# A change to a kernel

A Trainium2 kernel in Tile for eight cores. Each change is traced through the code before it is run; then its result is given, and at the end why.

## The inputs

From the reference program:

~~~python
kernel_name = 'mk_vit_tower_d1_tok_img1024_r4_9f3988'
~~~

The reference program's inputs, by name, type and shape, before any split over the cores:

~~~text
x: bfloat16 [4, 512, 256, 4]
L0_tok_weight: bfloat16 [256, 4]
L0_tok_weighted_sum: bfloat16 [256, 256]
L0_attn_W_qkv: bfloat16 [256, 768]
L0_attn_b_qkv: bfloat16 [768]
L0_attn_W_proj: bfloat16 [256, 256]
L0_attn_b_proj: bfloat16 [256]
L0_ffn_Wr: bfloat16 [256, 8]
L0_ffn_br: bfloat16 [8]
L0_ffn_W1: bfloat16 [8, 256, 1024]
L0_ffn_b1: bfloat16 [8, 1024]
L0_ffn_W2: bfloat16 [8, 1024, 256]
L0_ffn_b2: bfloat16 [8, 256]
~~~

## The kernel

This version passes the check below.

~~~python
import contextlib
import numpy as np
import ml_dtypes
from concourse import mybir
import concourse.bass as bass
from concourse.kernels.custom_comms import mesh
from concourse.libnrt import PhysicalAddress, get_dma_mask_from_physical, logical_to_physical_core_id
F = mybir.dt.float32
B = mybir.dt.bfloat16
I32 = mybir.dt.int32
AF = mybir.ActivationFunctionType
OP = mybir.AluOpType
AX = mybir.AxisListType
GROUPS = [list(range(8))]
BF = ml_dtypes.bfloat16
def input_shard_spec():
    return {"x": (("core_a", "core_b"), None, None, None)}
def _slopes():
    s = np.array([2.0 ** (-0.5 * (i + 1)) for i in range(16)], np.float32)
    return s.astype(BF).astype(np.float32)
def _constants():
    sl = _slopes()
    iloc = np.arange(256, dtype=np.float32)
    qc = np.zeros((2, 128, 4, 256), np.float32)
    kc = np.zeros((128, 4, 512), np.float32)
    for h in range(16):
        t, r = h // 4, 32 * (h % 4)
        for par in range(2):
            qc[par, r + 16, t, 128:] = sl[h]
            qc[par, r + 17, t, 128:] = -iloc[128:]
            qc[par, r + 18, t, :] = par * sl[h]
            qc[par, r + 19, t, :] = -iloc * par
        kc[r + 16, t, 0:128] = iloc[:128]
        kc[r + 17, t, 0:128] = sl[h]
        kc[r + 18, t, 256:] = iloc - 256
        kc[r + 19, t, 256:] = sl[h]
    p = np.arange(128)
    tri = np.minimum(p[None, :] - p[:, None], 0).astype(np.float32)
    slopes = np.array([2.0 ** (-0.5 * (i + 1)) for i in range(16)])
    decay = np.exp(slopes[None, :, None] * np.minimum(p[:, None, None] - p[None, None, :], 0)).astype(np.float32)
    eye = np.eye(128, dtype=np.float32)
    upper = (p[:, None] < p[None, :]).astype(np.float32)
    iota1 = np.broadcast_to(np.arange(1, 257, dtype=np.float32), (128, 256))
    misc = np.concatenate([eye, tri, upper, iota1], axis=1)
    pmask = np.zeros((8, 128, 8), np.float32)
    for r in range(8):
        pmask[r, :, :r] = 1.0
    return qc, kc, decay, misc, pmask
def kernel(tc, ins, outs):
    nc = tc.nc
    qc_np, kc_np, se_np, misc_np, pmask_np = _constants()
    qc_d = nc.inline_tensor(qc_np.astype(BF), name="c_qc")
    kc_d = nc.inline_tensor(kc_np.astype(BF), name="c_kc")
    se_d = nc.inline_tensor(se_np.astype(BF), name="c_se")
    misc_d = nc.inline_tensor(misc_np.astype(BF), name="c_misc")
    pmask_d = nc.inline_tensor(pmask_np, name="c_pmask")
    xin = ins["x"][:, :, :, :].rearrange("b t i d -> (b t) (i d)")
    with (
        tc.tile_pool(name="sb", bufs=1) as sb,
        tc.tile_pool(name="wk", bufs=2) as wk,
        nc.allow_non_contiguous_dma(reason="small bias vectors"),
        contextlib.ExitStack() as phase,
    ):
        pbig = phase.enter_context(tc.tile_pool(name="pbig", bufs=2, space=bass.MemoryType.PSUM))
        psm = phase.enter_context(tc.tile_pool(name="psm", bufs=2, space=bass.MemoryType.PSUM))
        pacc = phase.enter_context(tc.tile_pool(name="pacc", bufs=2, space=bass.MemoryType.PSUM))
        def big(shape, dt=F):
            return pbig.tile(shape, dt, name="big", tag="big")
        def sm(shape, dt=F):
            return psm.tile(shape, dt, name="sm", tag="sm")
        def acc(shape, dt=F):
            return pacc.tile(shape, dt, name="acc", tag="acc")
        ET = mybir.EngineType
        pid = nc.sync.partition_id()
        half = pid % 2
        identt = sb.tile([128, 128], B, name="identt")
        wsb = sb.tile([128, 2, 256], B, name="wsb")
        wsm = sb.tile([128, 2, 4], B, name="wsm")
        xs = [sb.tile([128, 2, 1024], B, name=f"x{hf}") for hf in range(2)]
        wqkv = sb.tile([128, 2, 768], B, name="wqkv")
        qc = sb.tile([128, 4, 256], B, name="qc")
        kc = sb.tile([128, 4, 512], B, name="kc")
        decay = sb.tile([128, 16, 128], B, name="decay")
        misc = sb.tile([128, 640], B, name="misc")
        bv = sb.tile([128, 2], B, name="bv")
        wproj = sb.tile([128, 2, 256], B, name="wproj")
        bproj = sb.tile([1, 256], B, name="bproj")
        bpc = sb.tile([128, 2], B, name="bpc")
        br = sb.tile([128, 8], B, name="br")
        wr = sb.tile([128, 2, 8], B, name="wr")
        pmask = sb.tile([128, 8], F, name="pmask")
        b1p = sb.tile([128, 1024], B, name="b1p")
        b1T = sb.tile([128, 8, 8], F, name="b1T")
        b2p = sb.tile([8, 256], B, name="b2p")
        w1 = [sb.tile([128, 2, 1024], B, name=f"w1_{e}") for e in range(8)]
        w2 = [sb.tile([128, 8, 256], B, name=f"w2_{e}") for e in range(8)]
        bqkv = ins["L0_attn_b_qkv"]
        junk = sb.tile([128, 512], B, name="junk")
        brow = sb.tile([1, 2, 16, 32], B, name="brow")
        quarter = sb.tile([1, 2], B, name="quarter")
        nc.vector.memset(junk[:], 0.0)
        nc.vector.memset(brow[:], 0.0)
        nc.vector.memset(quarter[:, 0:1], 0.25)
        nc.vector.memset(quarter[:, 1:2], 1.0)
        oT = sb.tile([128, 2, 768], B, name="oT")
        SW = sb.tile([128, 2, 768], B, name="SW")
        nc.vector.memset(b1p[:], 0.0)
        nc.vector.memset(SW[:], 0.0)
        every = [sb.tile([128, 8, 256], B, name=f"every{t}") for t in range(2)]
        wqk = sb.tile([128, 2, 2, 16, 32], B, name="wqk")
        nc.gpsimd.memset(wqk[:], 0.0)
        with tc.manual_schedule(engines={ET.SP}):
            nc.scalar.dma_start(out=identt[:], in_=misc_d[:, 0:128])
            nc.scalar.dma_start(out=wsb[:], in_=ins["L0_tok_weighted_sum"][:, :].rearrange("(b p) i -> p b i", p=128))
            nc.scalar.dma_start(out=wsm[:], in_=ins["L0_tok_weight"][:, :].rearrange("(b p) d -> p b d", p=128))
            for t in range(2):
                nc.sync.dma_start(out=xs[0][:, t, :], in_=xin[bass.ds(half * 256 + t * 128, 128), :])
            nc.sync.dma_start(out=xs[1][:], in_=xin[bass.ds((1 - half) * 256, 256), :].rearrange("(t p) f -> p t f", p=128))
            nc.scalar.dma_start(out=wqkv[:], in_=ins["L0_attn_W_qkv"][:, :].rearrange("(b p) f -> p b f", p=128))
            nc.sync.dma_start(out=qc[:], in_=qc_d[bass.ds(half, 1), :, :, :].rearrange("o p t q -> p (o t) q"))
            nc.scalar.dma_start(out=brow[:, :, :, 0:16], in_=bqkv[0:512].rearrange("(o w h d) -> o w h d", o=1, w=2, d=16))
            nc.sync.dma_start(out=kc[:], in_=kc_d[:, :, :])
            nc.sync.dma_start(out=bv[:], in_=bqkv[512:768].rearrange("(b p) -> p b", p=128))
            nc.sync.dma_start(out=decay[:], in_=se_d[:, :, :])
            nc.sync.dma_start(out=misc[:, 128:640], in_=misc_d[:, 128:640])
            nc.sync.dma_start(out=wproj[:], in_=ins["L0_attn_W_proj"][:, :].rearrange("(b p) f -> p b f", p=128))
            nc.sync.dma_start(out=bproj[:], in_=ins["L0_attn_b_proj"][:].rearrange("(o c) -> o c", o=1))
            nc.sync.dma_start(out=bpc[:], in_=ins["L0_attn_b_proj"][:].rearrange("(b p) -> p b", p=128))
            nc.sync.dma_start(out=br[:], in_=ins["L0_ffn_br"][:].partition_broadcast(128))
            nc.sync.dma_start(out=wr[:], in_=ins["L0_ffn_Wr"][:, :].rearrange("(b p) e -> p b e", p=128))
            nc.sync.dma_start(out=pmask[:], in_=pmask_d[bass.ds(pid, 1), :, :].rearrange("o p r -> (o p) r"))
            nc.sync.dma_start(out=b1p[0:8, :], in_=ins["L0_ffn_b1"][:, :])
            nc.sync.dma_start(out=b2p[:], in_=ins["L0_ffn_b2"][:, :])
            for e in range(8):
                nc.sync.dma_start(out=w1[e][:], in_=ins["L0_ffn_W1"][e, :, :].rearrange("(k p) h -> p k h", p=128))
                nc.sync.dma_start(out=w2[e][:], in_=ins["L0_ffn_W2"][e, :, :].rearrange("(k p) h -> p k h", p=128))
        ident = identt[:]
        upper = misc[:, 256:384]
        iota1 = misc[:, 384:640]
        dg = sb.tile([128, 2, 4, 128], B, name="dg")
        wsmf = sb.tile([128, 2, 4], F, name="wsmf")
        wt_hi = sb.tile([128, 2, 4, 256], B, name="wt_hi")
        va = sb.tile([128, 4, 16, 17], B, name="va")
        mhalf = sb.tile([128, 2], F, name="mhalf")
        bqkf = sb.tile([128, 2, 4], F, name="bqkf")
        hnT = sb.tile([128, 2, 512], B, name="hnT")
        hres = sb.tile([128, 2, 256], F, name="hres")
        qa = sb.tile([128, 4, 256], B, name="qa")
        ka = sb.tile([128, 4, 512], B, name="ka")
        wflat = wqk[:].rearrange("p c w h d -> p c w (h d)")
        wbb = sb.tile([128, 2, 128], B, name="wbb")
        ones = sb.tile([128, 128], B, name="ones")
        avg = sb.tile([128, 128], B, name="avg")
        wrc = sb.tile([128, 2, 8], F, name="wrc")
        wrs = sb.tile([128, 2, 2, 8], B, name="wrs")
        wpT = sb.tile([128, 2, 256], B, name="wpT")
        wpr = sb.tile([128, 2, 8], F, name="wpr")
        wprs = sb.tile([128, 2, 2, 8], B, name="wprs")
        wts_ = sb.tile([128, 2, 2, 4, 8], B, name="wts_")
        wtr = sb.tile([128, 2, 4, 8], F, name="wtr")
        wtrs = sb.tile([128, 2, 2, 4, 8], B, name="wtrs")
        lres = sb.tile([128, 2, 8], F, name="lres")
        def token_weights(ib, ob, ps):
            nc.tensor.matmul(ps, wsb[:, ob, ib * 128:(ib + 1) * 128], dg[:, ob], start=True, stop=True)
            return wt_hi[:, ib, :, ob * 128:(ob + 1) * 128]
        xT = {}
        def turn_x(hf, t, copy):
            xp = (sm if hf == 0 else acc)([128, 8, 128], B)
            for ib in range(2):
                for d in range(4):
                    src = xs[hf][:, t, :].rearrange("p (b i d) -> p b i d", b=2, d=4)[:, ib, :, d]
                    nc.tensor.transpose(xp[:, ib * 4 + d, :], src, ident)
            xT[hf, t] = sb.tile([128, 8, 128], B, name=f"xT{hf}{t}")
            copy(xT[hf, t][:], xp[:])
        hps, hns, pads = {}, {}, {}
        stat = {}
        def tokens(hf, t, pool, c0=0, c1=8):
            if c0 == 0:
                if hf == 1:
                    pads[t] = pool([128, 512])
                    hps[hf, t] = pads[t][:, 0:256]
                else:
                    hps[hf, t] = pool([128, 256])
            hp = hps[hf, t]
            for c in range(c0, c1):
                nc.tensor.matmul(hp[:], xT[hf, t][:, c, :], wt_hi[:, c // 4, c % 4, :], start=(c == 0), stop=(c == 7), skip_group_check=True)
        def moments(hf, t):
            hp = hps[hf, t]
            st = wk.tile([128, 6], F, name="st")
            mv = wk.tile([128, 2], F, name="mv")
            rstd = wk.tile([128, 1], F, name="rstd")
            nc.vector.bn_stats(st[:], hp[:])
            nc.vector.bn_aggr(mv[:], st[:])
            nc.vector.tensor_scalar(rstd[:], mv[:, 1:2], 1e-5, None, op0=OP.add)
            nc.gpsimd.tensor_tensor(rstd[:], rstd[:], mhalf[:, 0:1], op=OP.pow)
            stat[hf, t] = mv, rstd
        def moments1():
            st = wk.tile([128, 2, 6], F, name="st1")
            mv = wk.tile([128, 2, 2], F, name="mv1")
            rstd = wk.tile([128, 2], F, name="rstd1")
            for t in range(2):
                nc.vector.bn_stats(st[:, t, :], hps[1, t][:])
            yield
            for t in range(2):
                nc.vector.bn_aggr(mv[:, t, :], st[:, t, :])
            yield
            nc.vector.tensor_scalar(rstd[:], mv[:, :, 1], 1e-5, None, op0=OP.add)
            nc.gpsimd.tensor_tensor(rstd[:], rstd[:], mhalf[:, 0:2], op=OP.pow)
            for t in range(2):
                stat[1, t] = mv[:, t, :], rstd[:, t:t + 1]
            yield
        def normal(hf, t):
            hp, (mv, rstd) = hps[hf, t], stat[hf, t]
            hn = wk.tile([128, 256], B, name="hn")
            nc.vector.tensor_scalar(hn[:], hp[:], mv[:, 0:1], rstd[:], op0=OP.subtract, op1=OP.mult)
            hns[hf, t] = hn
        def turn_h(hf, t):
            tp = (big if hf == 0 else sm)([128, 2, 128], B)
            for cb in range(2):
                nc.tensor.transpose(tp[:, cb, :], hns[hf, t][:, cb * 128:(cb + 1) * 128], ident)
            c0 = hf * 256 + t * 128
            nc.vector.tensor_copy(hnT[:, :, c0:c0 + 128], tp[:])
        def queries(t, pool=sm):
            ps = pool([128, 256])
            for cb in range(2):
                nc.tensor.matmul(ps[:], wflat[:, cb, 0, t * 128:(t + 1) * 128], hnT[:, cb, 0:256], start=(cb == 0), stop=(cb == 1))
            nc.vector.scalar_tensor_tensor(qa[:, t, :], ps[:], bqkf[:, 0, t:t + 1], qc[:, t, :], op0=OP.add, op1=OP.add)
        def keys(hf, t, pool=sm):
            ps = pool([128, 256])
            cs = slice(hf * 256, hf * 256 + 256)
            for cb in range(2):
                nc.tensor.matmul(ps[:], wflat[:, cb, 1, t * 128:(t + 1) * 128], hnT[:, cb, cs], start=(cb == 0), stop=(cb == 1))
            nc.vector.scalar_tensor_tensor(ka[:, t, cs], ps[:], bqkf[:, 1, t:t + 1], kc[:, t, cs], op0=OP.add, op1=OP.add)
        def values(hf, copy):
            ps = sm([128, 2, 256])
            for t in range(2):
                for cb in range(2):
                    c0 = hf * 256 + t * 128
                    nc.tensor.matmul(ps[:, t, :], hnT[:, cb, c0:c0 + 128], wqkv[:, cb, 512:768], start=(cb == 0), stop=(cb == 1))
            copy(va[:, hf * 2:hf * 2 + 2, :, 0:16], ps[:].rearrange("p t (h d) -> p t h d", d=16))
        pv, pw = [], []
        pts = {}
        def router_weights():
            ps = sm([128, 8])
            for cb in range(2):
                nc.tensor.matmul(ps[:], avg[:], wr[:, cb, :], start=(cb == 0), stop=(cb == 1))
            for cb in range(2):
                nc.vector.tensor_tensor(wrc[:, cb, :], wr[:, cb, :], ps[:], op=OP.subtract)
            nc.vector.tensor_copy(wrs[:, :, 0, :], wrc[:])
            nc.vector.tensor_tensor(wrs[:, :, 1, :], wrc[:], wrs[:, :, 0, :], op=OP.subtract)
            tp = sm([128, 2, 256], B)
            for a in range(2):
                for b in range(2):
                    nc.tensor.transpose(tp[:, b, a * 128:(a + 1) * 128], wproj[:, a, b * 128:(b + 1) * 128], ident)
            nc.vector.tensor_copy(wpT[:], tp[:])
        def expert_bias():
            ps = sm([128, 8, 8])
            for hb in range(8):
                nc.tensor.matmul(ps[:, hb, :], b1p[0:8, hb * 128:(hb + 1) * 128], identt[0:8, 0:8], start=True, stop=True)
            nc.vector.tensor_copy(b1T[:], ps[:])
        def output_bias():
            ps = sm([128, 256])
            for cb in range(2):
                nc.tensor.matmul(ps[:], bv[:, cb:cb + 1].to_broadcast([128, 128]), wproj[:, cb, :], start=(cb == 0), stop=False)
            nc.tensor.matmul(ps[:], ones[0:1, :], bproj[:], start=False, stop=True)
            nc.vector.tensor_copy(obias[:], ps[:])
        def residual_fold():
            wt = wk.tile([128, 2, 4, 8], F, name="wt")
            nc.vector.tensor_tensor(wt[:], wsm[:].unsqueeze(3).to_broadcast([128, 2, 4, 8]), wrc[:].unsqueeze(2).to_broadcast([128, 2, 4, 8]), op=OP.mult)
            nc.vector.tensor_copy(wts_[:, :, 0], wt[:])
            nc.vector.tensor_tensor(wts_[:, :, 1], wt[:], wts_[:, :, 0], op=OP.subtract)
        def folds():
            p1 = big([128, 2, 8])
            p2 = sm([128, 2, 4, 8])
            for a in range(2):
                for b in range(2):
                    for i in range(2):
                        nc.tensor.matmul(p1[:, a, :], wpT[:, b, a * 128:(a + 1) * 128], wrs[:, b, i, :], start=(b == 0 and i == 0), stop=(b == 1 and i == 1))
            for ib in range(2):
                for ob in range(2):
                    for i in range(2):
                        nc.tensor.matmul(p2[:, ib], wsb[:, ob, ib * 128:(ib + 1) * 128], wts_[:, ob, i], start=(ob == 0 and i == 0), stop=(ob == 1 and i == 1))
            nc.vector.tensor_copy(wpr[:], p1[:])
            nc.vector.tensor_copy(wtr[:], p2[:])
            nc.vector.tensor_copy(wprs[:, :, 0, :], wpr[:])
            nc.vector.tensor_copy(wtrs[:, 0], wtr[:])
            nc.vector.tensor_tensor(wprs[:, :, 1, :], wpr[:], wprs[:, :, 0, :], op=OP.subtract)
            nc.vector.tensor_tensor(wtrs[:, 1], wtr[:], wtrs[:, 0], op=OP.subtract)
        rl = []
        def residual_logits(q):
            if q == 0:
                rl.append(big([128, 2, 8]))
            ps = rl[0]
            for c in range(8):
                for i in range(2):
                    nc.tensor.matmul(ps[:, q, :], xT[0, q][:, c, :], wtrs[:, i, c // 4, c % 4, :], start=(c == 0 and i == 0), stop=False)
            for i in range(2):
                for cb in range(2):
                    nc.tensor.matmul(ps[:, q, :], bv[:, cb:cb + 1].to_broadcast([128, 128]), wprs[:, cb, i, :], start=False, stop=False)
                    nc.tensor.matmul(ps[:, q, :], bpc[:, cb:cb + 1].to_broadcast([128, 128]), wrs[:, cb, i, :], start=False, stop=(i == 1 and cb == 1))
            if q == 1:
                nc.vector.tensor_copy(lres[:], ps[:])
        def stay1(n):
            for i in range(n):
                nc.tensor.matmul(pads[i % 2][:, 256:512], junk[:, 0:128], junk[:, 0:256], start=False, stop=False, skip_group_check=True)
        def stay(n):
            for i in range(n):
                nc.tensor.matmul(pw[i % 2][:, 272:512], junk[:, 0:128], junk[:, 0:240], start=False, stop=False, skip_group_check=True)
        def scores(hf, pair):
            t, g = pair // 2, (pair % 2) * 2
            pt = sb.tile([128, 2, 2, 256], B, name=f"pt{hf}{pair}", tag="pt", bufs=9)
            ps = big([128, 2, 2, 256])
            for k in range(2):
                for a in range(2):
                    r = 32 * (g + a)
                    nc.tensor.matmul(ps[:, a, k, :], ka[r:r + 32, t, (hf * 2 + k) * 128:(hf * 2 + k + 1) * 128], qa[r:r + 32, t, :], start=True, stop=True, tile_position=(r, 0))
            nc.scalar.activation(pt[:], ps[:], AF.Exp)
            pts[hf, pair] = pt
        def fade(pair):
                pt = pts[0, pair]
                dgl = pt[:].rearrange("p a k (s q) -> p a (k s) q", q=128)[:, :, 0::3, :]
                nc.gpsimd.tensor_tensor(dgl, dgl, decay[:, pair * 2:pair * 2 + 2, :].unsqueeze(2).to_broadcast([128, 2, 2, 128]), op=OP.mult)
        def weighted(hf, pair):
            pt = pts[hf, pair]
            for a in range(2):
                h = pair * 2 + a
                for q in range(2):
                    for k in range(2):
                        if len(pv) < 2:
                            pw.append(acc([128, 512]))
                            pv.append(pw[-1][:, 0:272].rearrange("p (h d) -> p h d", d=17))
                        nc.tensor.matmul(pv[q][:, h, :], pt[:, a, k, q * 128:(q + 1) * 128], va[:, hf * 2 + k, h, :], start=(hf == 0 and h == 0 and k == 0), stop=(hf == 1 and k == 1), skip_group_check=True)
        h2 = sb.tile([128, 2, 256], F, name="h2")
        xnb = sb.tile([128, 2, 256], B, name="xnb")
        st2 = sb.tile([128, 2, 6], F, name="st2")
        mv2 = sb.tile([128, 2, 2], F, name="mv2")
        rstd2 = sb.tile([128, 2], F, name="rstd2")
        lg = sb.tile([128, 2, 8], F, name="lg")
        lgc = sb.tile([128, 2, 8], F, name="lgc")
        rs = sb.tile([128, 2, 16], F, name="rs")
        y = sb.tile([128, 2, 256], B, name="y")
        yT = [sb.tile([128, 2, 128], B, name=f"yT{cb}") for cb in range(2)]
        obias = sb.tile([128, 256], F, name="obias")
        hhi = sb.tile([128, 2, 256], B, name="hhi")
        hlo = sb.tile([128, 2, 256], B, name="hlo")
        nmean = sb.tile([128, 2], F, name="nmean")
        nbias = sb.tile([128, 2], F, name="nbias")
        okm = sb.tile([128, 32], F, name="okm")
        okc = sb.tile([128, 1], F, name="okc")
        okb = sb.tile([128, 1], B, name="okb")
        bad = sb.tile([1, 4], I32, name="bad")
        lp = pp = okp = None
        def split_residual():
            nc.gpsimd.tensor_tensor(hres[:], hres[:], obias[:].unsqueeze(1).to_broadcast([128, 2, 256]), op=OP.add)
            nc.gpsimd.tensor_copy(hhi[:], hres[:])
            nc.gpsimd.tensor_tensor(hlo[:], hres[:], hhi[:], op=OP.subtract)
        def normalise(h0, h1):
            for q in range(2):
                nc.vector.reciprocal(rs[:, q, h0:h1], pv[q][:, h0:h1, 16])
            for q in range(2):
                nc.vector.tensor_tensor(y[:, q, h0 * 16:h1 * 16].rearrange("p (h d) -> p h d", d=16), pv[q][:, h0:h1, 0:16], rs[:, q, h0:h1].unsqueeze(2).to_broadcast([128, h1 - h0, 16]), op=OP.mult)
        def turn_y(cb, copy):
            tp = big([128, 2, 128], B)
            for q in range(2):
                nc.tensor.transpose(tp[:, q, :], y[:, q, cb * 128:(cb + 1) * 128], ident)
            copy(yT[cb][:], tp[:])
        def carry():
            for q in range(2):
                for i, part in enumerate((hhi, hlo)):
                    nc.tensor.matmul(pp[:, q, :], ident, part[:, q, :], start=(q == 0 and i == 0), stop=False, skip_group_check=True)
        def project(cb):
            for q in range(2):
                nc.tensor.matmul(pp[:, q, :], yT[cb][:, q, :], wproj[:, cb, :], start=False, stop=(cb == 1), skip_group_check=True)
            for q in range(2):
                for i in range(2):
                    nc.tensor.matmul(lp[:, q, :], yT[cb][:, q, :], wprs[:, cb, i, :], start=(cb == 0 and q == 0 and i == 0), stop=(cb == 1 and i == 1), skip_group_check=True)
        def check():
            yield nc.vector.tensor_scalar(okm[:], rs[:].rearrange("p q h -> p (q h)"), 1e-15, None, op0=OP.is_ge)
            yield nc.vector.scalar_tensor_tensor(okm[:], rs[:].rearrange("p q h -> p (q h)"), 1e15, okm[:], op0=OP.is_le, op1=OP.mult, accum_out=okc[:])
            yield nc.vector.tensor_copy(okb[:], okc[:])
            nc.tensor.matmul(okp, ones[:], okb[:], start=False, stop=True, skip_group_check=True)
            yield nc.vector.tensor_scalar(bad[:, 0:1], lp[0:1, 2, 0:1], 4095.5, None, op0=OP.is_lt)
        def moments2(ok):
            for q in range(2):
                nc.vector.bn_stats(st2[:, q, :], pp[:, q, :])
            nc.scalar.copy(h2[:], pp[:])
            if ok:
                next(ok)
            nc.vector.bn_aggr(mv2[:, 0, :], st2[:, 0, :])
            nc.vector.bn_aggr(mv2[:, 1, :], st2[:, 1, :])
            nc.vector.tensor_scalar(rstd2[:], mv2[:, :, 1], 1e-5, None, op0=OP.add)
            nc.gpsimd.tensor_tensor(rstd2[:], rstd2[:], mhalf[:, 0:2], op=OP.pow)
            nc.vector.tensor_scalar(nmean[:], mv2[:, :, 0], -1.0, None, op0=OP.mult)
            if ok:
                residual_logits(1)
            nc.vector.tensor_tensor(lgc[:], lp[:, 0:2, :], lres[:], op=OP.add)
        def spin(n, pool=big):
            wu = pool([128, 512])
            for i in range(n):
                nc.tensor.matmul(wu[:, 0:128], junk[:, 0:128], junk[:, 0:128], start=True, stop=True)
        def halves(out, in_):
            nc.scalar.copy(out[:, 0:4, :], in_[:, 0:4, :])
            nc.vector.tensor_copy(out[:, 4:8, :], in_[:, 4:8, :])
        with tc.manual_schedule(engines={ET.PE, ET.DVE, ET.Activation, ET.Pool}):
            wu = big([128, 512])
            for i in range(9):
                nc.tensor.matmul(wu[:], junk[:, 0:128], junk[:], start=True, stop=True)
            nc.gpsimd.memset(mhalf[:], -0.5)
            nc.vector.tensor_copy(wsmf[:], wsm[:])
            for ob in range(2):
                for d in range(4):
                    if ob == 1 and d >= 2:
                        nc.gpsimd.tensor_scalar(dg[:, ob, d, :], ident, wsmf[:, ob, d:d + 1], 0.0, op0=OP.mult, op1=OP.add)
                    else:
                        nc.vector.tensor_scalar(dg[:, ob, d, :], ident, wsmf[:, ob, d:d + 1], None, op0=OP.mult)
            for ob in range(2):
                for ib in range(2):
                    ps = (big, acc)[ob]([128, 512])
                    hi = token_weights(ib, ob, ps[:])
                    (nc.scalar.copy if ib == 0 else nc.vector.tensor_copy)(hi, ps[:])
            turn_x(0, 0, halves)
            turn_x(0, 1, halves)
            spin(6)
            nc.gpsimd.memset(va[:, :, :, 16:17], 1.0)
            for cb in range(2):
                nc.gpsimd.tensor_scalar(wqk[:, cb, 0, :, 0:16], wqkv[:, cb, 0:256].rearrange("p (h d) -> p h d", d=16), 0.25, 0.0, op0=OP.mult, op1=OP.add)
                nc.gpsimd.tensor_copy(wqk[:, cb, 1, :, 0:16], wqkv[:, cb, 256:512].rearrange("p (h d) -> p h d", d=16))
            nc.gpsimd.memset(ones[:], 1.0)
            nc.gpsimd.memset(oT[:], 0.0)
            tokens(0, 0, sm)
            moments(0, 0)
            tokens(0, 1, sm)
            moments(0, 1)
            turn_x(1, 0, nc.scalar.copy)
            bp = big([128, 2, 4])
            for w_ in range(2):
                for t in range(4):
                    nc.tensor.matmul(bp[:, w_, t:t + 1], brow[:, w_, t * 4:(t + 1) * 4, :], quarter[:, w_:w_ + 1], start=True, stop=True)
            nc.scalar.copy(bqkf[:], bp[:])
            turn_x(1, 1, nc.scalar.copy)
            normal(0, 0)
            normal(0, 1)
            for t in range(2):
                nc.scalar.copy(hres[:, t, :], hps[0, t][:])
            nc.gpsimd.memset(avg[:], 1.0 / 256.0)
            nc.gpsimd.memset(wbb[:], 0.0)
            for t in range(2):
                nc.gpsimd.memset(every[t][:], 0.0)
            turn_h(0, 0)
            tokens(1, 0, acc, 0, 3)
            turn_h(0, 1)
            tokens(1, 0, acc, 3, 6)
            queries(0)
            keys(0, 0)
            queries(1, big)
            tokens(1, 0, acc, 6, 8)
            tokens(1, 1, acc, 0, 2)
            scores(0, 0)
            fade(0)
            keys(0, 1)
            scores(0, 1)
            tokens(1, 1, acc, 2, 5)
            scores(0, 2)
            tokens(1, 1, acc, 5, 8)
            scores(0, 3)
            fade(1)
            m1 = moments1()
            next(m1)
            queries(2)
            next(m1)
            keys(0, 2)
            next(m1)
            stay1(3)
            queries(3)
            scores(0, 4)
            fade(2)
            keys(0, 3)
            stay1(3)
            scores(0, 5)
            fade(3)
            normal(1, 0)
            normal(1, 1)
            scores(0, 6)
            fade(4)
            turn_h(1, 0)
            turn_h(1, 1)
            scores(0, 7)
            fade(5)
            keys(1, 0)
            values(0, nc.vector.tensor_copy)
            scores(1, 0)
            fade(6)
            keys(1, 1)
            weighted(0, 0)
            stay(2)
            scores(1, 1)
            fade(7)
            values(1, nc.vector.tensor_copy)
            weighted(0, 1)
            scores(1, 2)
            keys(1, 2)
            weighted(0, 2)
            weighted(0, 3)
            scores(1, 3)
            keys(1, 3)
            weighted(0, 4)
            expert_bias()
            stay(2)
            scores(1, 4)
            output_bias()
            weighted(0, 5)
            weighted(1, 0)
            stay(2)
            scores(1, 5)
            split_residual()
            weighted(0, 6)
            weighted(1, 1)
            weighted(1, 2)
            scores(1, 6)
            router_weights()
            residual_fold()
            weighted(0, 7)
            weighted(1, 3)
            stay(2)
            scores(1, 7)
            weighted(1, 4)
            stay(2)
            weighted(1, 5)
            normalise(0, 8)
            pp = sm([128, 2, 256])
            folds()
            carry()
            weighted(1, 6)
            weighted(1, 7)
            normalise(8, 16)
            turn_y(0, nc.scalar.copy)
            ok = check()
            next(ok)
            residual_logits(0)
            turn_y(1, nc.vector.tensor_copy)
            lp = sm([128, 3, 8])
            okp = lp[:, 2, 0:1]
            project(0)
            next(ok)
            next(ok)
            project(1)
            moments2(ok)
            spin(8)
        def exact_attention():
            tri = sb.tile([128, 4, 128], F, name="tri", tag="ptf", bufs=1)
            for hh in range(4):
                nc.vector.tensor_scalar(tri[:, hh, :], misc[:, 128:256], 2.0 ** (-0.5 * (hh + 1)), None, op0=OP.mult)
            qt = sb.tile([128, 256], B, name="qt", tag="pt", bufs=9)
            kt = sb.tile([128, 512], B, name="kt", tag="pt", bufs=9)
            with tc.For_i(0, 4, 1) as t:
                nc.vector.tensor_copy(qt[:], qa[:, bass.ds(t, 1), :].rearrange("p o q -> p (o q)"))
                nc.vector.tensor_copy(kt[:], ka[:, bass.ds(t, 1), :].rearrange("p o k -> p (o k)"))
                for hh in range(4):
                    r = 32 * hh
                    for q in range(2):
                        ps = big([128, 512])
                        nc.tensor.matmul(ps[:], qt[r:r + 32, q * 128:(q + 1) * 128], kt[r:r + 32, :], start=True, stop=True, tile_position=(r, 0))
                        dia = ps[:, q * 128:(q + 1) * 128]
                        nc.vector.tensor_tensor(dia, dia, tri[:, hh, :], op=OP.add)
                        mx = wk.tile([128, 1], F, name="mx")
                        nc.vector.reduce_max(mx[:], ps[:], axis=AX.X)
                        nc.vector.tensor_scalar(mx[:], mx[:], -1.0, None, op0=OP.mult)
                        pe = sb.tile([128, 512], B, name="pe", tag="pt", bufs=9)
                        nc.scalar.activation(pe[:], ps[:], AF.Exp, bias=mx[:])
                        tp = big([128, 4, 128], B)
                        for k in range(4):
                            nc.tensor.transpose(tp[:, k, :], pe[:, k * 128:(k + 1) * 128], ident)
                        pq = sb.tile([128, 4, 128], B, name="pq", tag="pt", bufs=9)
                        nc.vector.tensor_copy(pq[:], tp[:])
                        for k in range(4):
                            nc.tensor.matmul(pv[q][:, bass.ds(t * 4 + hh, 1), :], pq[:, k, :], va[:, k, bass.ds(t * 4 + hh, 1), :], start=(k == 0), stop=(k == 3))
                nc.vector.tensor_scalar(tri[:], tri[:], 0.25, None, op0=OP.mult)
        flag = nc.values_load(bad[0:1, 0:1], min_val=0, max_val=1, skip_runtime_bounds_check_because="a comparison gives 0 or 1")
        with tc.If(flag > 0):
            exact_attention()
            carry()
            normalise(0, 16)
            for cb in range(2):
                turn_y(cb, nc.vector.tensor_copy)
                project(cb)
            moments2(None)
        top = sb.tile([128, 2, 8], F, name="top")
        ntop = sb.tile([128, 2], F, name="ntop")
        ex = sb.tile([128, 2, 8], F, name="ex")
        sel = sb.tile([128, 2, 8], B, name="sel")
        wts = sb.tile([128, 2, 8], F, name="wts")
        wsum = sb.tile([128, 2], F, name="wsum")
        rank1 = sb.tile([128, 2, 8], F, name="rank1")
        cnt = sb.tile([128, 8], F, name="cnt")
        cnti = sb.tile([1, 8], I32, name="cnti")
        offi = sb.tile([1, 8], I32, name="offi")
        scan = sb.tile([1, 8], F, name="scan")
        zero8 = sb.tile([1, 8], F, name="zero8")
        nc.gpsimd.memset(zero8[:], 0.0)
        warm = sb.tile([1, 1], F, name="warm")
        with tc.manual_schedule(engines={ET.PE, ET.DVE, ET.Activation}):
            nc.vector.tensor_tensor(nbias[:], nmean[:], rstd2[:], op=OP.mult)
            nc.scalar.activation(xnb[:, 0, :], h2[:, 0, :], AF.Identity, bias=nbias[:, 0:1], scale=rstd2[:, 0:1])
            for q in range(2):
                nc.vector.scalar_tensor_tensor(lg[:, q, :], lgc[:, q, :], rstd2[:, q:q + 1], br[:], op0=OP.mult, op1=OP.add)
            for q in range(2):
                nc.vector.max(top[:, q, :], lg[:, q, :])
            for q in range(2):
                nc.vector.tensor_scalar(sel[:, q, :], lg[:, q, :], top[:, q, 1:2], None, op0=OP.is_ge)
            spin(10)
            rk = sm([128, 3, 8])
            nc.tensor.matmul(rk[:, 2, :], ones[:], sel[:, 0, :], start=True, stop=False)
            nc.tensor.matmul(rk[:, 2, :], ones[:], sel[:, 1, :], start=False, stop=True)
            nc.tensor.matmul(rk[:, 0, :], upper, sel[:, 0, :], start=True, stop=True)
            nc.tensor.matmul(rk[:, 1, :], ones[:], sel[:, 0, :], start=True, stop=False)
            nc.tensor.matmul(rk[:, 1, :], upper, sel[:, 1, :], start=False, stop=True)
            spin(6)
            nc.vector.tensor_scalar(ntop[:], top[:, :, 0], -1.0, None, op0=OP.mult)
            nc.vector.tensor_scalar(xnb[:, 1, :], h2[:, 1, :], mv2[:, 1, 0:1], rstd2[:, 1:2], op0=OP.subtract, op1=OP.mult)
            for q in range(2):
                nc.scalar.activation(ex[:, q, :], lg[:, q, :], AF.Exp, bias=ntop[:, q:q + 1])
            nc.scalar.activation(warm[:], ex[0:1, 1, 0:1], AF.Gelu)
            nc.vector.tensor_scalar(cnti[:], rk[0:1, 2, :], 1.0, None, op0=OP.max)
            nc.vector.tensor_copy(cnt[:], rk[:, 2, :])
            nc.vector.scalar_tensor_tensor(rank1[:], rk[:, 0:2, :], 1.0, sel[:], op0=OP.add, op1=OP.mult)
        cnt_all = sb.tile([128, 8, 8], F, name="cnt_all")
        mesh.tile_mesh_allgather_device(tc, cnt_all[:], cnt[:], "R p f -> S p R f", replica_groups=GROUPS)
        phase.close()
        pm = phase.enter_context(tc.tile_pool(name="pm", bufs=1, space=bass.MemoryType.PSUM, reuse_waits="tile"))
        pn = [nc.tensor.shape_register(e) for e in range(16)]
        an = [nc.scalar.shape_register(e) for e in range(16)]
        dn = [nc.vector.shape_register(e) for e in range(8)]
        vals = {}
        def load_counts(et):
            _, vals[et] = nc.values_load_multi_w_load_instructions(cnti[0:1, :], engines=[et], min_val=1, max_val=256, skip_runtime_bounds_check_because="counts of 256 tokens, raised to at least 1")
        def set_shapes(eng, regs, et, e0, step):
            v = vals[et][e0 % 8:e0 % 8 + 4]
            eng.move_shape(regs[e0:e0 + 4], [[(1, n), (step, 2)] if step else [(int(e0 < 8), n)] for n in v])
        def offsets():
            yield nc.vector.tensor_tensor_scan(scan[:], cnt[0:1, :], zero8[:], 0.0, op0=OP.add, op1=OP.add)
            yield nc.vector.tensor_tensor(scan[:], scan[:], cnt[0:1, :], op=OP.subtract)
            yield nc.vector.tensor_scalar(offi[:], scan[:], 512.0, None, op0=OP.min)
        offs = {}
        def load_offsets(et):
            _, offs[et] = nc.values_load_multi_w_load_instructions(offi[0:1, :], engines=[et], min_val=0, max_val=512, skip_runtime_bounds_check_because="lowered to at most 512")
        wb = sb.tile([128, 2, 128], F, name="wb")
        S = sb.tile([128, 8, 2, 256], B, name="S")
        ST = sb.tile([128, 8, 128], B, name="ST")
        osb = sb.tile([128, 4, 256], B, name="osb")
        ots = [sb.tile([128, 2, 256], B, name=f"ots{i}") for i in range(2)]
        for i in range(2):
            nc.gpsimd.memset(ots[i][:], 0.0)
        xgs = [sb.tile([128, 2, 256], B, name=f"xgs{i}") for i in range(2)]
        gT = [sb.tile([128, 8, 256], B, name=f"gT{i}") for i in range(2)]
        def select(e):
            for t in range(2):
                nc.vector.tensor_scalar(S[:, e, t, :], iota1, rank1[:, t, e:e + 1], None, op0=OP.is_equal)
        def weigh(e, eng, et):
            for t in range(2):
                if eng is nc.gpsimd:
                    eng.tensor_scalar(SW[:, t, bass.ds(offs[et][e], 256)], S[:, e, t, :], wb[:, t, e:e + 1], 0.0, op0=OP.mult, op1=OP.add)
                else:
                    eng.tensor_scalar(SW[:, t, bass.ds(offs[et][e], 256)], S[:, e, t, :], wb[:, t, e:e + 1], None, op0=OP.mult)
        tmp = sb.tile([128, 8, 8], F, name="tmp")
        base = sb.tile([128, 8], F, name="base")
        gr = sb.tile([128, 2, 8], F, name="gr")
        def gates():
            for q in range(2):
                yield nc.vector.scalar_tensor_tensor(wts[:, q, :], ex[:, q, :], 1.0, sel[:, q, :], op0=OP.mult, op1=OP.mult, accum_out=wsum[:, q:q + 1])
            yield nc.vector.reciprocal(wsum[:], wsum[:])
            yield nc.vector.tensor_tensor(wts[:], wts[:], wsum[:].unsqueeze(2).to_broadcast([128, 2, 8]), op=OP.mult)
        def keep():
            yield nc.vector.tensor_tensor(tmp[:], cnt_all[:].rearrange("p r e -> p e r"), pmask[:].unsqueeze(1).to_broadcast([128, 8, 8]), op=OP.mult)
            yield nc.vector.reduce_sum(base[:], tmp[:], axis=AX.X)
            yield nc.vector.tensor_tensor(gr[:], rank1[:], base[:].unsqueeze(1).to_broadcast([128, 2, 8]), op=OP.add)
            yield nc.vector.scalar_tensor_tensor(wb[:, :, 0:8], gr[:], 512.0, wts[:], op0=OP.is_le, op1=OP.mult)
        fin = pm.tile([128, 2, 256], F, name="fin")
        state = {}
        def gather(e):
            xg = pm.tile([128, 2, 256], F, name="xg", tag="xg", bufs=1)
            for cb in range(2):
                for t in range(2):
                    nc.tensor.matmul(xg[:, cb, :].shape_from_register(pn[e]), xnb[:, t, cb * 128:(cb + 1) * 128], S[:, e, t, :].shape_from_register(pn[e]), start=(t == 0), stop=(t == 1))
            nc.vector.tensor_copy(xgs[e % 2][:].shape_from_register(dn[e]), xg[:].shape_from_register(dn[e]))
        def first(e):
            for u in range(4):
                hp = pm.tile([128, 2, 256], F, name="hp", tag="hp", bufs=4)
                for k in range(2):
                    hb = u * 2 + k
                    o = hp[:, k, :].shape_from_register(pn[e])
                    if u < 0:
                        nc.tensor.matmul(o, b1p[:, hb * 128:(hb + 1) * 128], ident[:, e:e + 1].to_broadcast([128, 256]).shape_from_register(pn[8 + e]), start=True, stop=False)
                    for cb in range(2):
                        nc.tensor.matmul(o, w1[e][:, cb, hb * 128:(hb + 1) * 128], xgs[e % 2][:, cb, :].shape_from_register(pn[e]), start=(u >= 0 and cb == 0), stop=(cb == 1))
                if u < 0:
                    nc.scalar.activation(gT[e % 2][:, u * 2:(u + 1) * 2, :].shape_from_register(an[8 + e]), hp[:].shape_from_register(an[8 + e]), AF.Gelu)
                    continue
                for k in range(2):
                    hb = u * 2 + k
                    nc.scalar.activation(gT[e % 2][:, hb, :].shape_from_register(an[e]), hp[:, k, :].shape_from_register(an[e]), AF.Gelu, bias=b1T[:, hb, e:e + 1])
        def second(e):
            op_ = pm.tile([128, 2, 256], F, name="op", tag="op", bufs=2)
            for cb in range(2):
                for hb in range(8):
                    nc.tensor.matmul(op_[:, cb, :].shape_from_register(pn[e]), w2[e][:, hb, cb * 128:(cb + 1) * 128], gT[e % 2][:, hb, :].shape_from_register(pn[e]), start=(hb == 0), stop=(hb == 7))
            nc.vector.tensor_copy(ots[e % 2][:].shape_from_register(dn[e]), op_[:].shape_from_register(dn[e]))
        def place(e):
            nc.vector.tensor_copy(oT[:, :, bass.ds(offs[ET.DVE][e], 256)], ots[e % 2][:])
        wTp = sb.tile([128, 2, 128], B, name="wTp")
        with tc.manual_schedule(engines={ET.PE, ET.DVE, ET.Activation, ET.Pool}):
            load_counts(ET.PE)
            set_shapes(nc.tensor, pn, ET.PE, 0, 0)
            set_shapes(nc.tensor, pn, ET.PE, 8, 0)
            load_counts(ET.Activation)
            set_shapes(nc.scalar, an, ET.Activation, 0, 0)
            set_shapes(nc.scalar, an, ET.Activation, 8, 256)
            set_shapes(nc.scalar, an, ET.Activation, 4, 0)
            set_shapes(nc.scalar, an, ET.Activation, 12, 256)
            off_, gate_, keep_ = offsets(), gates(), keep()
            select(0)
            load_counts(ET.DVE)
            set_shapes(nc.vector, dn, ET.DVE, 0, 256)
            gather(0)
            select(1)
            set_shapes(nc.tensor, pn, ET.PE, 4, 0)
            set_shapes(nc.tensor, pn, ET.PE, 12, 0)
            next(off_)
            next(gate_)
            first(0)
            select(2)
            next(off_)
            gather(1)
            next(gate_)
            next(off_)
            next(gate_)
            select(3)
            gather(2)
            next(gate_)
            load_offsets(ET.Pool)
            set_shapes(nc.vector, dn, ET.DVE, 4, 256)
            load_offsets(ET.DVE)
            next(keep_)
            for i in range(1, 9):
                if i < 8:
                    first(i)
                if i < 6:
                    gather(i + 2)
                if i == 1:
                    next(keep_)
                if 1 <= i < 5:
                    select(i + 3)
                if i == 1:
                    next(keep_)
                if i == 8:
                    sp = pm.tile([128, 8, 128], B, name="xg", tag="xg", bufs=1)
                    for j in range(8):
                        nc.tensor.transpose(sp[:, j, :], SW[:, j % 2, (j // 2) * 128:(j // 2 + 1) * 128], ident)
                    nc.scalar.copy(ST[:], sp[:])
                if i == 1:
                    next(keep_)
                    nc.gpsimd.tensor_copy(wbb[:, :, 0:8], wb[:, :, 0:8])
                if 1 <= i < 5:
                    for e in range(0 if i == 1 else i + 3, i + 4):
                        weigh(e, nc.gpsimd, ET.Pool)
                second(i - 1)
                place(i - 1)
                if i == 6:
                    tp = pm.tile([128, 2, 128], B, name="xg", tag="xg", bufs=1)
                    for t in range(2):
                        nc.tensor.transpose(tp[:, t, :], wbb[:, t, :], ident)
                    nc.scalar.copy(wTp[:], tp[:])
                if i == 7:
                    for t in range(2):
                        nc.tensor.matmul(fin[:, t, :], wTp[0:8, t, :], b2p[:], start=(t == 0), stop=False, skip_group_check=True)
            for h in range(2):
                tr = pm.tile([128, 2, 256], B, name="hp", tag="hp", bufs=4)
                for j in range(4):
                    b = h * 2 + j // 2
                    nc.tensor.transpose(tr[:, j // 2, (j % 2) * 128:(j % 2 + 1) * 128], oT[:, j % 2, b * 128:(b + 1) * 128], ident)
                (nc.vector.tensor_copy, nc.scalar.copy)[h](osb[:, h * 2:h * 2 + 2, :], tr[:])
            res = [sb.tile([128, 256], B, name=f"res{t}") for t in range(2)]
            for t in range(2):
                for b in range(4):
                    nc.tensor.matmul(fin[:, t, :], ST[:, b * 2 + t, :], osb[:, b, :], start=False, stop=(b == 3), skip_group_check=True)
                nc.vector.tensor_tensor(res[t][:], fin[:, t, :], h2[:, t, :], op=OP.add)
        with tc.collective(replica_groups=GROUPS, shared_outs=[e[:] for e in every], sems=2) as cc:
            for arm in tc.SwitchCoreId([ET.Pool]):
                chip = arm.logical - arm.logical % 8
                phys = [logical_to_physical_core_id(chip + r, arm.node_id_4) for r in range(8)]
                rank = arm.logical % 8
                if rank == 0:
                    cc.wait_entry_barrier(synchronizes=[e[:] for e in every])
                    total = sum(get_dma_mask_from_physical(p, phys[0]).bit_count() for p in phys[1:])
                    for t in range(2):
                        cc.wait_inc(cc.sems[t], total, acquire=[every[t][:]])
                else:
                    to = PhysicalAddress.from_phys(phys[0], node_id=arm.node_id_4)
                    for t in range(2):
                        cc.remote_dma(
                            every[t][:, rank, :], res[t][:], remote_sem=cc.sems[t], pid=to.pnc, routing_id=to.rid,
                            dma_engine_mask=get_dma_mask_from_physical(phys[rank], phys[0]),
                        )
        rows = outs[0][:, :, :].rearrange("b t c -> (b t) c").rearrange("(r t p) c -> t p r c", t=2, p=128)
        for t in range(2):
            nc.sync.dma_start(out=rows[t][:, 0, :], in_=res[t][:])
        for t in range(2):
            (nc.sync, nc.scalar)[t].dma_start(out=rows[t][:, 1:8, :], in_=every[t][:, 1:8, :])
~~~

## The check

Each version is built for the chip and then run in the instruction-level simulator with its race detector on. The run must end, and the outputs must be finite and agree with the reference within bounds. A version can fail by a data race, a semaphore race, a deadlock, NaN or inf, wrong values, a read of memory that it has not written, or a refusal by the build. The simulator fills memory that was never written with NaN and refuses most reads of bytes that still belong to an earlier tile. Tile gives a tile its slot at its first write; tiles of one tag take their slots in the order in which the code first writes them, while other ready work may be reordered; a deadlock over slots is found when the kernel is built.

## Change 1, to the kernel above

~~~diff
--- before.py
+++ after.py
@@ -504,7 +504,6 @@
             scores(1, 3)
             keys(1, 3)
             weighted(0, 4)
-            expert_bias()
             stay(2)
             scores(1, 4)
             output_bias()
@@ -528,6 +527,7 @@
             weighted(1, 5)
             normalise(0, 8)
             pp = sm([128, 2, 256])
+            expert_bias()
             folds()
             carry()
             weighted(1, 6)
@@ -688,11 +688,11 @@
                 for k in range(2):
                     hb = u * 2 + k
                     o = hp[:, k, :].shape_from_register(pn[e])
-                    if u < 0:
+                    if u < 2:
                         nc.tensor.matmul(o, b1p[:, hb * 128:(hb + 1) * 128], ident[:, e:e + 1].to_broadcast([128, 256]).shape_from_register(pn[8 + e]), start=True, stop=False)
                     for cb in range(2):
-                        nc.tensor.matmul(o, w1[e][:, cb, hb * 128:(hb + 1) * 128], xgs[e % 2][:, cb, :].shape_from_register(pn[e]), start=(u >= 0 and cb == 0), stop=(cb == 1))
-                if u < 0:
+                        nc.tensor.matmul(o, w1[e][:, cb, hb * 128:(hb + 1) * 128], xgs[e % 2][:, cb, :].shape_from_register(pn[e]), start=(u >= 2 and cb == 0), stop=(cb == 1))
+                if u < 2:
                     nc.scalar.activation(gT[e % 2][:, u * 2:(u + 1) * 2, :].shape_from_register(an[8 + e]), hp[:].shape_from_register(an[8 + e]), AF.Gelu)
                     continue
                 for k in range(2):
~~~

### Trace

1. Hunks in order.
   - Hunk 1 drops `expert_bias()` from between `weighted(0, 4)` and `stay(2)`. That removes one "sm" PSUM tile, eight PE matmuls and one DVE copy into `b1T` at that place.
   - Hunk 2 puts the call after `pp = sm([128, 2, 256])` and before `folds()`. The "sm" tag has bufs=2.
   - Hunk 3 turns `u < 0` into `u < 2` three times in `first(e)`. It touches the "hp" banks, `b1p`, `ident`, registers `pn[8+e]` and `an[8+e]`, and `gT`.

2. Hunk 1: does anything between the old and new place read `b1T`? Its only reader is the `bias=b1T[:, hb, e:e + 1]` line in `first`, in a later block. The PE list becomes `weighted(0, 4)`, `stay(2)`, `scores(1, 4)`. `stay` writes `pw` columns 272:512 and needs nothing from "sm". The removal takes no needed wait with it.

3. Hunk 2: can slots deadlock, since `pp` is named before the `expert_bias` tile? A slot is given at first write, and `pp` is first written in `carry()`. First writes after `output_bias`, up to `lp`, are: router `ps`, router `tp`, bias `ps`, `p2`, `pp`, `lp`. With slots A and B these fall as A, B, A, B, A, B.
   - Bias `ps` needs router `ps` read; its readers are the `wrc` subtractions, earlier on DVE.
   - `p2` needs `tp` read by the `wpT` copy, also earlier.
   - `pp` needs the `b1T` copy. On DVE that stands after `normalise(0, 8)`, which reads pairs 0 to 3 of both halves and, since Tile serializes same-bank pairs within a tile, waits for every `weighted` call traced before it. The last of these, `weighted(1, 5)`, precedes it on PE.
   - `lp` needs the `wtr` copy from `folds`.

   Each wait points backwards in both engine orders, so no cycle forms.

4. Are the moved matmuls' operands written? `b1p[0:8]` comes from its memset and DMA, and `identt` from its DMA. All eight outputs are single-matmul groups with `start=True` on disjoint columns. The PSUM page says `first_mm` clears bits and leaves data, so earlier columns survive.

5. Hunk 3, bias matmul: what do the shapes hold? `set_shapes(nc.tensor, pn, ET.PE, 8, 0)` gives `[(int(e0 < 8), n)]` = (0, n) for `pn[8..11]`; the call with 12 does the same for `pn[12..15]`. `pn[0..7]` hold (1, n). Index `e0 % 8` gives 0 and 4, so `pn[8+e]` has the same n as `pn[e]`. The moving operand is therefore column e of the identity repeated n times, against an output of n columns. Both sets are loaded before `first(0)`, and `first(4)` uses `pn[12]`, also set.

6. Values: output row m gets the sum over p of `b1p[p, hb*128+m] * ident[p, e]` = b1[e, hb*128+m]. Rows 8 to 127 of `b1p` could be NaN if unwritten; `nc.vector.memset(b1p[:], 0.0)` closes that. Both operands are bf16 with K=128, and the product with one is exact.

7. Flags at u=0: k=0 bias has start, `w1` cb=0 has start `(u >= 2 and cb == 0)` = False, so it adds; cb=1 stops. Then k=1 bias starts in the same 2 KiB bank and clears k=0's bits. Is k=0 still accumulating? Its group has already issued cb=1, and the tensor engine page has matmuls completing in program order, so its data stands. At u=1 this repeats with hb=2, 3. At u=2 and u=3, start is True at cb=0 and the biased activations run with hb=4 to 7.

8. Activation: `an[8+e]` comes from calls 8 and 12 with step 256: (1, n), (256, 2). On `hp` that reads columns 0:n of both halves, exactly the n columns PE wrote. On `gT[:, u*2:(u+1)*2, :]` it writes rows 2u and 2u+1 with their pitch of 256. `second` reads `gT[:, hb, :]` over `pn[e]`, n columns, so no unwritten column is met. No bias is added twice, because `continue` skips the loop with `b1T`.

9. "hp" rotation: still four tiles per expert in four slots, each freed by its activation. PE and ACT meet on one bank only through the tile's tracked dependency. `gT[e % 2]` for e+2 is written after `second(e)` is issued, and Tile orders that reuse. The added PE work depends on nothing new except `b1p`, `ident` and the registers `pn[8+e]`.

10. Weighing: no fault was found. The riskiest new access is the two-row activation over `hp` and `gT` through `an[8+e]`; `set_shapes(nc.scalar, an, ET.Activation, 8, 256)` and its partner with 12 close it. The slot order in step 3 also closes. The forecast is that the version passes.

Verdict before the run: it passes the check (chance of passing: 93 in 100).

### Result

The version passed the check.

## Why change 1 passed

A near version deadlocked:

~~~text
concourse.bass_interp.DeadlockException: Deadlock detected!
Tile sm_910 (needed by I-911, InstMatmult from kernel.py::259) is waiting for a slot of tag 'sm' (without tag= or offset=, a tile's tag is its name) of pool 'psm' (bufs=2); all of that tag's slots are held by sm_776, sm_859.
If the tiles on a line above must be live at the same time, raise bufs= for their tag or give some of them another tag.
Core 0, ins I-912, InstMatmult from kernel.py::259 deadlocked waiting for instruction I-911, InstMatmult from kernel.py::259 to start in instruction I-912
[cut]
~~~

From that version to this one:

~~~diff
--- before.py
+++ after.py
@@ -528,4 +528,5 @@
             normalise(0, 8)
             pp = sm([128, 2, 256])
+            expert_bias()
             folds()
             carry()
@@ -545,5 +546,4 @@
             project(1)
             moments2(ok)
-            expert_bias()
             spin(8)
         def exact_attention():
~~~

The easiest place to break was the position of `expert_bias()` among the tiles of tag "sm", which has bufs=2. Its `ps = sm([128, 8, 8])` now stands after `pp = sm([128, 2, 256])`, but a tile takes its slot at its first write. `pp` is first written in `carry()`, so the bias tile precedes `pp` and `lp`. Its slot comes from the router's first `ps`, already read by the `wrc` subtractions, and `nc.vector.tensor_copy(b1T[:], ps[:])` frees it for `pp`. The bank is never needed together with both long-lived tiles.

The near version called it after `moments2(ok)`. There `pp` and `lp` hold both slots and stay live, because the later `tc.If(flag > 0)` block runs `carry()`, `project(cb)` and `moments2(None)` on them. The message says `sm_910` waits while all slots are held by `sm_776, sm_859`; line 259 of the kernel is the matmul in `expert_bias`, so `sm_910` is the bias tile, and the holders are `pp` and `lp`, the only earlier "sm" tiles with accesses still to come. The release had to come after instructions that follow the waiting matmul in order. The rule (slot at first write, held until the last access) is Tile's; the message confirms the full tag. That cycle stopped the build, so nothing reached a chip.

The bias matmul for `u < 2` adds `b1` through `ident[:, e:e + 1]`, and `shape_register` counts match.

The trace in hindsight. Step 3 decided it: the "sm" first writes in order, giving A, B, A, B, A, B with `pp` after the bias tile. Recounted, the order holds: router `ps`, router `tp`, bias `ps`, `p2`, `pp`, `lp`. One count in step 1 is false: hunk 3 turns `u < 0` into `u < 2` twice, and its third change turns `u >= 0` into `u >= 2` in `start=`; step 7 reads that flag correctly, so the verdict did not depend on it. Step 3 did not say that `pp` and `lp` live on into the `tc.If` block, which is what makes a later call fail; at the place chosen it is not needed. The pass settles for the simulator the doubts of steps 5 to 8 on shapes, flags and the bias sum. How a chip runs these register-shaped activations is not run. No step rested on left-out lines.

To carry over. When a call that takes a tile from a two-slot tag is moved, list the tag's first writes in order and check which tiles are still live there, including those that a later conditional block reads or writes again.
